# A change to a kernel

A Trainium2 kernel in Tile for eight cores. Each change is traced through the code before it is run; then its result is given, and at the end why.

## The inputs

From the reference program:

~~~python
kernel_name = 'mk_macaron_d2_jaxref_r8_be6ae6'
~~~

The reference program's inputs, by name, type and shape, before any split over the cores:

~~~text
L0_attn_x: bfloat16 [16, 512, 128]
L0_attn_WQ: bfloat16 [128, 128]
L0_attn_WK: bfloat16 [128, 128]
L0_attn_WV: bfloat16 [128, 128]
L0_ffn_Wg: bfloat16 [128, 8]
L0_ffn_bg: bfloat16 [8]
L0_ffn_W1: bfloat16 [8, 128, 512]
L0_ffn_b1: bfloat16 [8, 512]
L0_ffn_W2: bfloat16 [8, 512, 128]
L0_ffn_b2: bfloat16 [8, 128]
L1_attn_W_in: bfloat16 [512, 128]
L1_attn_conv_w1: bfloat16 [256, 4]
L1_attn_conv_b1: bfloat16 [256]
L1_attn_conv_w2: bfloat16 [256, 4]
L1_attn_conv_b2: bfloat16 [256]
L1_attn_conv_gates: bfloat16 [2]
L1_attn_W_x: bfloat16 [96, 256]
L1_attn_W_dt: bfloat16 [256, 64]
L1_attn_b_dt: bfloat16 [256]
L1_attn_A_log: bfloat16 [256, 16]
L1_attn_D_param: bfloat16 [256]
L1_attn_W_out: bfloat16 [128, 256]
L1_ffn_gate_w: bfloat16 [128, 8]
L1_ffn_w1: bfloat16 [8, 128, 512]
L1_ffn_b1: bfloat16 [8, 512]
L1_ffn_w2: bfloat16 [8, 512, 128]
L1_ffn_b2: bfloat16 [8, 128]
L1_ffn_gamma: bfloat16 [128]
L1_ffn_beta: bfloat16 [128]
~~~

## The kernel

This version passes the check below. Parts that the changes do not touch are left out, as marked.

~~~python
import concourse.bass as bass
import concourse.tile as tile
from concourse import mybir
from concourse.masks import make_identity
A = mybir.AluOpType
F = mybir.ActivationFunctionType
AX = mybir.AxisListType
BF = mybir.dt.bfloat16
FH = mybir.dt.float16
F32 = mybir.dt.float32
I32 = mybir.dt.int32
U32 = mybir.dt.uint32
CAP = 2458.0
EPS = 1e-5
NEG = -1.0e30
ALL = [list(range(8))]
def input_shard_spec():
    return {"L0_attn_x": (("core_a", "core_b", "hbm"), None, None)}
def kernel(tc, ins, outs):
    from contextlib import ExitStack
    nc = tc.nc
    V, S, G, PE, SP = nc.vector, nc.scalar, nc.gpsimd, nc.tensor, nc.sync
    out = outs[0]
    es = ExitStack()
    with es:
# ... lines 26 to 33 left out
        ygp = es.enter_context(tc.sbuf_pool(name="ygp", bufs=2))
        mm = es.enter_context(tc.psum_pool(name="mm", bufs=2))
        yp = es.enter_context(tc.psum_pool(name="yp", bufs=2))
        ap_ = es.enter_context(tc.psum_pool(name="ac", bufs=2))
        mp = es.enter_context(tc.psum_pool(name="mp", bufs=2))
        dram = es.enter_context(tc.tile_pool(name="dr", bufs=1, space=bass.MemoryType.DRAM))
        pid = V.partition_id()
        xin = ins["L0_attn_x"]
        xb = [w1p.tile([128, 4, 128], BF, name=f"xk0{h}") for h in range(2)]
        for h in range(2):
            SP.dma_start(out=xb[h][:], in_=xin[h, :, :].rearrange("(p j) d -> p j d", j=4))
        def load(name, shape, ap, dt=BF):
            t = cst.tile(shape, dt, name=name)
            SP.dma_start(out=t[:], in_=ap)
            return t
# ... lines 49 to 53 left out
        b2r = [None, None]
        def load_moe(i, pre, w1, b1, w2, b2):
            W1[i] = cst.tile([128, 8, 512], BF, name=f"W1_{i}")
            W2[i] = cst.tile([128, 8, 4, 128], BF, name=f"W2_{i}")
            b1b[i] = load(f"b1b{i}", [128, 8, 4], ins[b1][:, :].rearrange("e (p c) -> p e c", c=4))
            b2r[i] = cst.tile([32, 4, 128], BF, name=f"b2r{i}")
            G.memset(b2r[i][:], 0.0)
            for q in range(4):
                SP.dma_start(out=W1[i][:, 2 * q : 2 * q + 2, :], in_=ins[w1][2 * q : 2 * q + 2, :, :].rearrange("e d f -> d e f"))
                SP.dma_start(out=W2[i][:, 2 * q : 2 * q + 2, :, :], in_=ins[w2][2 * q : 2 * q + 2, :, :].rearrange("e (p c) d -> p e c d", c=4))
            for j in range(4):
                SP.dma_start(out=b2r[i][8 * j : 8 * j + 8, j, :], in_=ins[b2][:, :])
        load_moe(0, "L0", "L0_ffn_W1", "L0_ffn_b1", "L0_ffn_W2", "L0_ffn_b2")
        WQ = load("WQ", [128, 128], ins["L0_attn_WQ"][:, :])
        WK = load("WK", [128, 128], ins["L0_attn_WK"][:, :])
        WV = load("WV", [128, 128], ins["L0_attn_WV"][:, :])
# ... lines 70 to 83 left out
        idf = cst.tile([128, 128], F32, name="idf")
        make_identity(nc, idf[:])
        idb = cst.tile([128, 128], BF, name="idb")
        idh = cst.tile([128, 128], FH, name="idh")
        G.tensor_copy(out=idb[:], in_=idf[:])
        G.tensor_copy(out=idh[:], in_=idf[:])
        onesb = cst.tile([128, 128], BF, name="onesb")
        G.memset(onesb[:], 1.0)
        U = cst.tile([128, 128], BF, name="U")
        G.affine_select(out=U[:], in_=onesb[:], pattern=[[1, 128]], compare_op=A.is_gt, fill=0.0, base=0, channel_multiplier=-1)
        cmask = cst.tile([128, 128], BF, name="cmask")
        G.memset(cmask[:], 0.0)
        G.affine_select(out=cmask[:], in_=cmask[:], pattern=[[-1, 128]], compare_op=A.is_ge, fill=NEG, base=0, channel_multiplier=1)
        iota8 = cst.tile([128, 8], F32, name="iota8")
        G.iota(iota8[:], pattern=[[1, 8]], base=0, channel_multiplier=0, allow_small_or_imprecise_dtypes=True)
        rtab = cst.tile([128, 16], F32, name="rtab")
        G.memset(rtab[:, 0:8], 1.0)
        G.memset(rtab[:, 8:16], 0.0)
        rlt = cst.tile([128, 8], F32, name="rlt")
        V.tensor_copy(out=rlt[:], in_=rtab[:, bass.ds(8 - pid, 8)])
        def tof(src, shape, name):
            t = cst.tile(shape, F32, name=name)
            G.tensor_copy(out=t[:], in_=src[:])
            return t
# ... lines 108 to 112 left out
        x = [cst.tile([128, 4, 128], F32, name=f"x{h}") for h in range(2)]
        for h in range(2):
            G.tensor_copy(out=x[h][:], in_=xb[h][:])
        def rsqrt(v, n):
            y = wk.tile([128, n], F32, name="rs_y")
            t = wk.tile([128, n], F32, name="rs_t")
            V.tensor_scalar(out=y[:].bitcast(I32), in0=v[:].bitcast(I32), scalar1=1, scalar2=None, op0=A.arith_shift_right)
            V.tensor_scalar(out=y[:].bitcast(I32), in0=y[:].bitcast(I32), scalar1=-1.0, scalar2=float(0x5F3759DF), op0=A.mult, op1=A.add)
            for _ in range(2):
                V.scalar_tensor_tensor(out=t[:], in0=y[:], scalar=-0.5, in1=y[:], op0=A.mult, op1=A.mult)
                V.tensor_tensor(out=t[:], in0=t[:], in1=v[:], op=A.mult)
                V.scalar_tensor_tensor(out=y[:], in0=t[:], scalar=1.5, in1=y[:], op0=A.add, op1=A.mult)
            return y
        epsq = cst.tile([128, 2], F32, name="epsq")
        G.memset(epsq[:, 0:1], EPS)
        G.memset(epsq[:, 1:2], EPS * EPS)
        def ln(h, dt, double=False, act=False, src=None):
            src = x[h] if src is None else src
            st = wk.tile([128, 4, 6], F32, name="ln_st")
            mv = wk.tile([128, 4, 2], F32, name="ln_mv")
# ... lines 133 to 138 left out
            if act:
                r = wk.tile([128, n], F32, name="ln_ra")
                lv = wk.tile([128, n], F32, name="ln_lv")
# ... lines 142 to 145 left out
            else:
                ve = wk.tile([128, n], F32, name=f"ln_ve{n}")
# ... lines 148 to 152 left out
            xn = f2p.tile([128, 4, 128], F32, name="f2k") if dt == F32 else wk.tile([128, 4, 128], dt, name="xnh")
            for j in range(4):
                V.tensor_scalar(out=xn[:, j, :], in0=src[:, j, :], scalar1=mv[:, j, 0:1], scalar2=r[:, j : j + 1], op0=A.subtract, op1=A.mult)
            if double:
                ca = wk.tile([128, 4], F32, name="ln_ca")
                cbv = wk.tile([128, 4], F32, name="ln_cb")
# ... lines 159 to 165 left out
        def residual(h, res):
            ca, cbv = res
            for j in range(4):
                G.tensor_scalar(out=x[h][:, j, :], in0=x[h][:, j, :], scalar1=ca[:, j : j + 1], scalar2=cbv[:, j : j + 1], op0=A.mult, op1=A.add)
        def route(h, xf, i):
            ps = mp.tile([128, 4, 8], F32, name="mps")
            for j in range(4):
                PE.matmul(ps[:, j, :], lhsT=xf[:, j * 128 : (j + 1) * 128], rhs=Wg[i][:], start=True, stop=True)
            yield
            lg = wk.tile([128, 4, 8], F32, name="lg")
            if i == 0:
                V.tensor_tensor(out=lg[:], in0=ps[:], in1=bg0[:].unsqueeze(1).to_broadcast([128, 4, 8]), op=A.add)
            else:
                V.tensor_copy(out=lg[:], in_=ps[:])
            mx = wk.tile([128, 4, 8], F32, name="mx")
            mi = wk.tile([128, 4, 8], U32, name="mi")
            for j in range(4):
                V.max(out=mx[:, j, :], in_=lg[:, j, :])
                V.max_index(out=mi[:, j, :], in_max=mx[:, j, :], in_values=lg[:, j, :])
            yield
            idx = wk.tile([128, 4, 2], F32, name="idx")
            V.tensor_copy(out=idx[:], in_=mi[:, :, 0:2])
            oh = wk.tile([128, 4, 2, 8], BF, name=f"oh{h}")
            for k in range(2):
                V.tensor_tensor(out=oh[:, :, k, :], in0=iota8[:].unsqueeze(1).to_broadcast([128, 4, 8]), in1=idx[:, :, k : k + 1].to_broadcast([128, 4, 8]), op=A.is_equal)
            df = wk.tile([128, 4], F32, name=f"df{h}")
            V.tensor_tensor(out=df[:], in0=mx[:, :, 0], in1=mx[:, :, 1], op=A.subtract)
            yield
            return oh, df
        def halfgates(df):
            th = wk.tile([128, 4], F32, name="th")
            S.activation(th[:], df[:], F.Tanh, scale=0.5)
            g = wk.tile([128, 4, 2], F32, name="g")
            V.tensor_scalar(out=g[:, :, 0], in0=th[:], scalar1=0.25, scalar2=0.25, op0=A.mult, op1=A.add)
            V.tensor_scalar(out=g[:, :, 1], in0=th[:], scalar1=-0.25, scalar2=0.25, op0=A.mult, op1=A.add)
            return g
        def gates(oh, g, h):
            w = wk.tile([128, 4, 8], F32, name=f"w{h}")
            t = wk.tile([128, 4, 8], F32, name="wt")
            V.tensor_tensor(out=w[:], in0=oh[:, :, 0, :], in1=g[:, :, 0:1].to_broadcast([128, 4, 8]), op=A.mult)
            V.tensor_tensor(out=t[:], in0=oh[:, :, 1, :], in1=g[:, :, 1:2].to_broadcast([128, 4, 8]), op=A.mult)
            V.tensor_tensor(out=w[:], in0=w[:], in1=t[:], op=A.add)
            return w
        def gatesT(w, h):
            ps = mp.tile([32, 128], F32, name="mps")
            PE.transpose(ps[:], w[:].rearrange("p j e -> p (j e)"), idf[:])
            wT = wk.tile([32, 128], FH, name=f"wT{h}")
            V.tensor_copy(out=wT[:], in_=ps[:])
            return wT
        def capacity(ohs):
            cps = mp.tile([128, 16], F32, name="mps")
            n = 0
            for h in range(2):
                for j in range(4):
                    PE.matmul(cps[:], lhsT=onesb[:], rhs=ohs[h][:, j, :, :], start=(n == 0), stop=(n == 7))
                    n += 1
            mine = wk.tile([128, 16], F32, name="cmine")
            V.tensor_copy(out=mine[:], in_=cps[:])
            every = wk.tile([128, 8, 16], F32, name="cevery")
            with tc.collective(replica_groups=ALL, shared_outs=[every[:]], sems=1) as cc:
                (recv,) = cc.sems
                inc = cc.remote_dma_broadcast_einops(every[:], mine[:], remote_sem=recv, repeat="R p f -> S p R f")
                cc.wait_inc(recv, 16, acquire=[every[:]])
            pos = []
            for h in range(2):
                pps = mp.tile([128, 4, 16], F32, name="mps")
                seq = []
                for jj in range(4):
                    seq.append((pps[:], U, ohs[h][:, jj, :, :].rearrange("p k e -> p (k e)").unsqueeze(1).to_broadcast([128, 4, 16])))
                if h == 1:
                    for jj in range(4):
                        seq.append((pps[:], onesb, ohs[0][:, jj, :, :].rearrange("p k e -> p (k e)").unsqueeze(1).to_broadcast([128, 4, 16])))
                for jj in range(3):
                    seq.append((pps[:, jj + 1 :, :], idb, ohs[h][:, jj, :, :].rearrange("p k e -> p (k e)").unsqueeze(1).to_broadcast([128, 3 - jj, 16])))
                for q, (o, l, r) in enumerate(seq):
                    PE.matmul(o, lhsT=l[:], rhs=r, start=(q == 0), stop=(q == len(seq) - 1), skip_group_check=True)
                ph = wk.tile([128, 4, 16], F32, name=f"pos{h}")
                V.tensor_copy(out=ph[:], in_=pps[:])
                pos.append(ph)
            em = wk.tile([128, 8, 16], F32, name="em")
            V.tensor_tensor(out=em[:], in0=every[:], in1=rlt[:].unsqueeze(2).to_broadcast([128, 8, 16]), op=A.mult)
            base = wk.tile([128, 16], F32, name="base")
            V.reduce_sum(out=base[:], in_=em[:].rearrange("p r k -> p k r"), axis=AX.X)
            tot = wk.tile([128, 8], F32, name="tot")
            V.reduce_sum(out=tot[:], in_=every[:, :, 0:8].rearrange("p r k -> p k r"), axis=AX.X)
            V.tensor_tensor(out=base[:, 8:16], in0=base[:, 8:16], in1=tot[:], op=A.add)
            thr = wk.tile([128, 16], F32, name="thr")
            V.tensor_scalar(out=thr[:], in0=base[:], scalar1=-1.0, scalar2=CAP, op0=A.mult, op1=A.add)
            res = []
            for h in range(2):
                kp = wk.tile([128, 4, 16], F32, name="kp")
                V.tensor_tensor(out=kp[:], in0=pos[h][:], in1=thr[:].unsqueeze(1).to_broadcast([128, 4, 16]), op=A.is_lt)
                o2 = wk.tile([128, 4, 2, 8], F32, name=f"ohk{h}")
                V.tensor_tensor(out=o2[:].rearrange("p j k e -> p j (k e)"), in0=kp[:], in1=ohs[h][:].rearrange("p j k e -> p j (k e)"), op=A.mult)
                res.append(o2)
            return res
        class Moe:
            def __init__(self, i, h, pool=True, wide=0, yact=False):
                self.yact = yact
                self.i, self.h, self.pool, self.wide = i, h, pool, wide
                self.out = None
                self.hT = {}
                self.acc = self.pend = self.ypend = None
                self.w = None
                self.done1 = self.done2 = 0
            def prep(self, act=False, lnact=False, src=None):
                h, i = self.h, self.i
                self.xT = wk.tile([128, 512], FH, name=f"xT{h}")
                xn, res = yield from ln(h, F32, double=(i == 1), act=lnact, src=src)
                ps = mp.tile([128, 512], F32, name="mps")
                for j in range(4):
                    PE.transpose(ps[:, j * 128 : (j + 1) * 128], xn[:, j, :], idf[:])
                yield
                self.xf = xf = f2p.tile([128, 512], F32, name="f2k")
                if act:
                    if i == 1:
                        S.activation(self.xT[:], ps[:], F.Identity, scale=gaf[:, 0:1], bias=bef[:, 0:1])
                    else:
                        S.copy(self.xT[:], ps[:])
                if i == 1:
                    V.tensor_scalar(out=xf[:], in0=ps[:], scalar1=gaf[:, 0:1], scalar2=bef[:, 0:1], op0=A.mult, op1=A.add)
                else:
                    V.tensor_copy(out=xf[:], in_=ps[:])
                if not act:
                    G.tensor_copy(out=self.xT[:], in_=xf[:])
                if res is not None:
                    residual(h, res)
                yield
            def route(self):
                self.oh, self.df = yield from route(self.h, self.xf, self.i)
            def th(self):
                self.g = halfgates(self.df)
            def gate(self, oh=None):
                self.w = gates(self.oh if oh is None else oh, self.g, self.h)
            def mm1(self, e, c0, c1):
                i = self.i
                if c0 == 0:
                    if self.wide == 2:
                        t = w1p.tile([128, 4, 512], FH, name=f"{'BC'[e // 4]}b{e % 4}")
                        self.hT[e] = [t[:, 0:2, :], t[:, 2:4, :]]
                    elif self.wide == 1 and e >= 6:
                        self.hT[e] = [dap.tile([128, 2, 512], FH, name="dA")[:] for _ in range(2)]
                    else:
                        t = htp.tile([128, 4, 512], FH, name="hT")
                        self.hT[e] = [t[:, 0:2, :], t[:, 2:4, :]]
                hT = self.hT[e]
                for c in range(c0, c1):
                    ps = mm.tile([128, 512], F32, name="mm1")
                    PE.matmul(ps[:], lhsT=W1[i][:, e, c::4], rhs=self.xT[:], start=True, stop=True)
                    S.activation(hT[c // 2][:, c % 2, :], ps[:], F.Gelu if i == 1 else F.Gelu_apprx_tanh, bias=b1[i][:, e, c : c + 1])
            def mm2(self, e, j0, j1):
                i, h = self.i, self.h
                hT = self.hT[e]
                if j0 == 0:
                    self.y = yp.tile([128, 4, 128], F32, name="y")
                y = self.y
                for j in range(j0, j1):
                    for c in range(4):
                        PE.matmul(y[:, j, :], lhsT=hT[c // 2][:, c % 2, j * 128 : (j + 1) * 128], rhs=W2[i][:, e, c, :], start=(c == 0), stop=(c == 3))
                if j1 == 4:
                    del self.hT[e]
                    self.ypend = (e, y)
            def gate_y(self):
                if self.ypend and self.w is not None:
                    e, y = self.ypend
                    self.ypend = None
                    yg = ygp.tile([128, 4, 128], FH, name="yg")
                    if self.yact:
                        for j in range(4):
                            S.activation(yg[:, j, :], y[:, j, :], F.Copy, scale=self.w[:, j, e : e + 1])
                    else:
                        V.tensor_tensor(out=yg[:], in0=y[:], in1=self.w[:, :, e : e + 1].to_broadcast([128, 4, 128]), op=A.mult)
                    self.pend = (e, yg)
                    if e == (5 if self.pool else 1):
                        self.wT = gatesT(self.w, self.h)
            def flush(self):
                if self.pend:
                    e, yg = self.pend
                    self.pend = None
                    first = 6 if self.pool else 2
                    if e < first:
                        self.last = G.tensor_tensor(out=x[self.h][:], in0=x[self.h][:], in1=yg[:], op=A.add)
                        return
                    if e == first:
                        self.acc = ap_.tile([128, 4, 128], F32, name="acc")
                        PE.matmul(self.acc[:], lhsT=self.wT[:], rhs=b2r[self.i][:], start=True, stop=False, skip_group_check=True)
                    PE.matmul(self.acc[:], lhsT=idh[:], rhs=yg[:], start=False, stop=(e == 7), skip_group_check=True)
            def finish(self):
                self.gate_y()
                self.flush()
                if self.out is None:
                    V.tensor_tensor(out=x[self.h][:], in0=x[self.h][:], in1=self.acc[:], op=A.add)
                else:
                    for u in range(2):
                        V.tensor_tensor(out=self.out[u][:].rearrange("p (j d) -> p j d", j=2), in0=x[self.h][:, 2 * u : 2 * u + 2, :], in1=self.acc[:, 2 * u : 2 * u + 2, :], op=A.add)
        fifo = []
        cur = [None]
        def half1(m):
            e, k = m.done1 // 2, m.done1 % 2
            m.mm1(e, 2 * k, 2 * k + 2)
            m.done1 += 1
            fifo.append((m, e, k))
        def pick(m, pri, early):
            cand = fifo if cur[0] is None else [t for t in fifo if t[0] is cur[0]]
            if cur[0] is None and pri is not None:
                cand = [t for t in fifo if t[0] is pri] + [t for t in fifo if t[0] is not pri]
            for t in cand:
                q, e, k = t
                if (q.w is None and not early) or q.done1 < 2 * e + 2 or (q is m and q.done1 == 2 * e + 2):
                    if pri is None:
                        return None
                    continue
                fifo.remove(t)
                cur[0] = q if k == 0 else None
                return t
            return None
        def tick(m=None, side=None, n=1, fast=False, lagj=0, pri=None, early=False):
            first, second = [], []
            if m is not None and m.done1 < 16:
                e, k = m.done1 // 2, m.done1 % 2
                first = [(e, 2 * k), (e, 2 * k + 1)]
                m.done1 += 1
            for _ in range(2 if (len(fifo) > 4 or m is None or fast) else 1):
                t = pick(m, pri, early)
                if t is None:
                    break
                second += [(t[0], t[1], 2 * t[2]), (t[0], t[1], 2 * t[2] + 1)]
            if first:
                fifo.append((m, first[0][0], first[0][1] // 2))
            per = (len(second) + 1) // 2 if first else len(second)
            for u in range(2):
                if first:
                    m.mm1(first[u][0], first[u][1], first[u][1] + 1)
                for q, e, j in second[u * per : (u + 1) * per]:
                    q.mm2(e, j, j + 1)
                    if j == lagj:
                        q.gate_y()
                    if j == lagj + 1:
                        q.flush()
                    if j == 3 and e == 7:
                        q.finish()
            if side is not None:
                for _ in range(n):
                    next(side, None)
        def drain(m, side=None, n=1):
            while any(q is m for q, _, _ in fifo):
                tick(None, side, n)
        C, vaug, pT = {}, [], []
        def setup_attn():
            mps_ = mp.tile([128, 128], F32, name="mps")
            PE.matmul(mps_[:], lhsT=WQ[:], rhs=WK[:], start=True, stop=True)
            Mqk = C['Mqk'] = cst.tile([128, 128], FH, name="Mqk")
            V.tensor_copy(out=Mqk[:], in_=mps_[:])
            wtp = mp.tile([128, 128], BF, name="mps")
            PE.transpose(wtp[:], WV[:], idb[:])
            WVT = C['WVT'] = cst.tile([128, 128], BF, name="WVT")
            V.tensor_copy(out=WVT[:], in_=wtp[:])
            vaug[:] = [cst.tile([128, 4, 130], FH, name="vaug")] * 2
            pT[:] = [cst.tile([128, 4, 512], FH, name="pT")] * 2
            G.memset(vaug[0][:], 1.0)
            G.memset(pT[0][:], 0.0)
        def xT_nat(h, name, act=False):
            xn, _ = yield from ln(h, FH)
            ps = mp.tile([128, 512], FH, name="mps")
            for j in range(4):
                PE.transpose(ps[:, j * 128 : (j + 1) * 128], xn[:, j, :], idh[:])
            yield
            xT = wk.tile([128, 512], FH, name=name)
# ... lines 434 to 439 left out
        def attn_a(h, st):
            xT = yield from xT_nat(h, "xTn")
            qps = mp.tile([128, 512], F32, name="mps")
            PE.matmul(qps[:], lhsT=C["Mqk"][:], rhs=xT[:], start=True, stop=True)
            qT = hp.tile([128, 512], FH, name="hs")
            V.tensor_scalar(out=qT[:], in0=qps[:], scalar1=float(128.0**-0.5), scalar2=None, op0=A.mult)
            yield
            nm = wk.tile([128, 4], F32, name="snm")
            m4 = wk.tile([128, 4], F32, name="sm")
            st["ss"], st["nm"] = [], nm
            for i in range(4):
                n = (i + 1) * 128
                sp_ = mp.tile([128, 512], F32, name="mps")
                PE.matmul(sp_[:, 0:n], lhsT=qT[:, i * 128 : n], rhs=xT[:, 0:n], start=True, stop=False, skip_group_check=True)
                PE.matmul(sp_[:, i * 128 : n], lhsT=idb[:], rhs=cmask[:], start=False, stop=True, skip_group_check=True)
                z = hp.tile([128, 512], BF, name="db")
                V.tensor_scalar(out=z[:, 0:n], in0=sp_[:, 0:n], scalar1=0.0, scalar2=NEG, op0=A.is_equal, op1=A.mult)
                s = f2p.tile([128, 512], F32, name="f2k")
# ... lines 458 to 461 left out
            vps = mp.tile([128, 4, 128], F32, name="mps")
# ... lines 463 to 466 left out
        def attn_b(h, st):
            ps = []
            for i in range(4):
                n = (i + 1) * 128
                p = dap.tile([128, 512], FH, name="dA")
# ... lines 472 to 474 left out
            for i in range(4):
                n = (i + 1) * 128
                p = ps[i]
                tp = mp.tile([128, 4, 128], FH, name="mps")
# ... lines 479 to 482 left out
            for jj in range(2):
                ops = mp.tile([128, 2, 130], F32, name="mps")
# ... lines 485 to 488 left out
                ri = wk.tile([128, 2], F32, name="ri")
# ... lines 490 to 494 left out
        def setup_mamba():
# ... lines 496 to 500 left out
            dg = cst.tile([128, 2, 2, 4, 128], BF, name="dg")
# ... lines 502 to 505 left out
            dD = cst.tile([128, 2, 128], BF, name="dD")
# ... lines 507 to 509 left out
            WinT = cst.tile([128, 4, 128], BF, name="WinT")
            tp = mp.tile([128, 4, 128], BF, name="mps")
# ... lines 512 to 514 left out
            WxT = cst.tile([128, 2, 96], BF, name="WxT")
            tp = mp.tile([128, 2, 96], BF, name="mps")
# ... lines 517 to 519 left out
            WdtT = cst.tile([64, 2, 128], BF, name="WdtT")
            tp = mp.tile([64, 2, 128], BF, name="mps")
# ... lines 522 to 524 left out
            WoT = cst.tile([128, 2, 128], BF, name="WoT")
            tp = mp.tile([128, 2, 128], BF, name="mps")
# ... lines 527 to 530 left out
            An = cst.tile([128, 2, 16], F32, name="An")
# ... lines 532 to 534 left out
            gm = cst.tile([128, 2], F32, name="gm")
            gmx = cst.tile([128, 1], F32, name="gmx")
# ... lines 537 to 539 left out
            gs = cst.tile([128, 1], F32, name="gs")
# ... lines 541 to 544 left out
            r["xpad"] = [[cst.tile([128, 518], FH, name=f"xpad{h}{c}") for c in range(2)] for h in range(2)]
# ... lines 546 to 549 left out
        bcd = [dram.tile([32, 512], FH, name=f"bcd{h}") for h in range(2)]
        def evac(act, o, i):
            if act:
                S.copy(o, i)
            else:
                V.tensor_copy(out=o, in_=i)
        def mamba_1(h, r, m, act=False):
            m["xT"] = yield from xT_nat(h, "xTn", act)
            yield
            for c in range(2):
                ps = mp.tile([128, 512], F32, name="mps")
                PE.matmul(ps[:], lhsT=r["WinT"][:, c, :], rhs=m["xT"][:], start=True, stop=True)
                evac(act, r["xpad"][h][c][:, 6:518], ps[:])
                yield
        def mamba_2(h, r, m):
            m["xc"], m["zs"], m["xk"] = [], [], []
            for c in range(2):
                xk = []
                for k in range(2):
                    ps = mp.tile([128, 512], F32, name="mps")
                    for j in range(4):
                        o = 6 - (3 - j) * (k + 1)
                        PE.matmul(ps[:], lhsT=r["dg"][:, k, c, j, :], rhs=r["xpad"][h][c][:, o : o + 512], start=(j == 0), stop=(j == 3))
                    t = w1p.tile([128, 512], FH, name=f"xk{k}{c}")
                    S.activation(t[:], ps[:], F.Silu, bias=r["cbf"][k][:, c : c + 1])
                    xk.append(t)
                m["xk"].append(xk)
            for c in range(2):
                ps = mp.tile([128, 512], F32, name="mps")
                PE.matmul(ps[:], lhsT=r["WinT"][:, 2 + c, :], rhs=m["xT"][:], start=True, stop=True)
                z = wk.tile([128, 512], FH, name=f"zs{c}")
                S.activation(z[:], ps[:], F.Silu)
                m["zs"].append(z)
        def mamba_3(h, r, m, act=False):
            for c in range(2):
                xk = m["xk"][c]
                xcc = wk.tile([128, 512], FH, name=f"xc{c}")
                V.tensor_scalar(out=xcc[:], in0=xk[0][:], scalar1=r["gm"][:, 0:1], scalar2=None, op0=A.mult)
                V.scalar_tensor_tensor(out=xcc[:], in0=xk[1][:], scalar=r["gm"][:, 1:2], in1=xcc[:], op0=A.mult, op1=A.add)
                m["xc"].append(xcc)
                yield
            ps = mp.tile([96, 512], F32, name="mps")
            for c in range(2):
                PE.matmul(ps[:], lhsT=r["WxT"][:, c, :], rhs=m["xc"][c][:], start=(c == 0), stop=(c == 1))
            bc = w1p.tile([96, 512], FH, name="bc")
            evac(act, bc[64:96, :], ps[64:96, :])
            SP.dma_start(out=bcd[h][:], in_=bc[64:96, :])
            evac(act, bc[0:64, :], ps[0:64, :])
            m["dtl"] = bc[0:64, :]
            yield
            m["Bb"] = [w1p.tile([128, 4, 512], FH, name=f"Bb{q}") for q in range(4)]
            m["Cb"] = [w1p.tile([128, 4, 512], FH, name=f"Cb{q}") for q in range(4)]
            for q in range(4):
                SP.dma_start(out=m["Bb"][q][:], in_=bcd[h][4 * q : 4 * q + 4, :].partition_broadcast(128))
                SP.dma_start(out=m["Cb"][q][:], in_=bcd[h][16 + 4 * q : 20 + 4 * q, :].partition_broadcast(128))
            yield
        def mamba_4(h, r, m):
            m["dls"], m["dxs"], m["yz"] = [], [], []
            for c in range(2):
                ps = mp.tile([128, 512], F32, name="mps")
                PE.matmul(ps[:], lhsT=r["WdtT"][:, c, :], rhs=m["dtl"], start=True, stop=True)
                dl = wk.tile([128, 512], F32, name=f"dl{c}")
                S.activation(dl[:], ps[:], F.Softplus, bias=r["bdtf"][:, c : c + 1])
                dx = wk.tile([128, 512], BF, name=f"dx{c}")
                G.tensor_tensor(out=dx[:], in0=dl[:], in1=m["xc"][c][:], op=A.mult)
                m["dls"].append(dl)
                m["dxs"].append(dx)
        def scan_a(r, m, q):
            c, n = q // 8, (q % 8) * 2
            dA = dap.tile([128, 2, 512], BF, name="dA")
            for q2 in range(2):
                S.activation(dA[:, q2, :], m["dls"][c][:], F.Exp, scale=r["An"][:, c, n + q2 : n + q2 + 1])
            m.setdefault("dA", {})[q] = dA
        late = []
        def scan_late():
            while late:
                late.pop(0)()
        def scan_b(r, m, q, direct=False):
            c, n = q // 8, (q % 8) * 2
            if n == 0:
                m[f"yps{c}"] = ap_.tile([128, 512], F32, name="acc")
                PE.matmul(m[f"yps{c}"][:], lhsT=r["dD"][:, c, :], rhs=m["xc"][c][:], start=True, stop=False)
            yps = m[f"yps{c}"]
            dA = m["dA"].pop(q)
            db = hp.tile([128, 2, 512], BF, name="db")
            if direct:
                for q2 in range(2):
                    ps = mp.tile([128, 512], F32, name="mps")
                    for c2 in range(2):
                        PE.matmul(ps[:], lhsT=r["WxT"][:, c2, 64 + n + q2 : 65 + n + q2].to_broadcast([128, 128]), rhs=m["xc"][c2][:], start=(c2 == 0), stop=(c2 == 1))
                    V.tensor_tensor(out=db[:, q2, :], in0=ps[:], in1=m["dxs"][c][:], op=A.mult)
            else:
                G.tensor_tensor(out=db[:], in0=m["dxs"][c][:].unsqueeze(1).to_broadcast([128, 2, 512]), in1=m["Bb"][n // 4][:, n % 4 : n % 4 + 2, :], op=A.mult)
            hs = hp.tile([128, 2, 512], BF, name="hs")
            for q2 in range(2):
                V.tensor_tensor_scan(out=hs[:, q2, :], data0=dA[:, q2, :], data1=db[:, q2, :], initial=0.0, op0=A.mult, op1=A.add)
                if q2 == 0:
                    scan_late()
            def cmul():
                hc = hcp.tile([128, 2, 512], BF, name="hc")
                (G if q % 3 == 1 else V).tensor_tensor(out=hc[:], in0=hs[:], in1=m["Cb"][n // 4][:, n % 4 : n % 4 + 2, :], op=A.mult)
                for q2 in range(2):
                    PE.matmul(yps[:], lhsT=idb[:], rhs=hc[:, q2, :], start=False, stop=(n + q2 == 15))
            late.append(cmul)
        def scan_end(m, c):
            t = w1p.tile([128, 512], BF, name=f"yz{c}")
            V.tensor_tensor(out=t[:], in0=m[f"yps{c}"][:], in1=m["zs"][c][:], op=A.mult)
            m["yz"].append(t)
        def mamba_b(h, r, m):
            ops = mp.tile([128, 4, 128], F32, name="mps")
            for j in range(4):
                for c in range(2):
                    PE.matmul(ops[:, j, :], lhsT=m["yz"][c][:, j::4], rhs=r["WoT"][:, c, :], start=(c == 0), stop=(c == 1))
            V.tensor_tensor(out=x[h][:], in0=ops[:], in1=x[h][:], op=A.add)
        def send(m, last):
            h = m.h
            for u in range(2):
                if last:
                    every = w1p.tile([128, 8, 256], BF, name=f"Bb{u}")
                else:
                    every = htp.tile([128, 8, 256], BF, name="hT")
                with tc.collective(replica_groups=ALL, shared_outs=[every[:]], sems=1) as cc:
                    (recv,) = cc.sems
                    cc.remote_dma_broadcast_einops(every[:], m.out[u][:], remote_sem=recv, repeat="R p f -> S p R f")
                    cc.wait_inc(recv, 16, acquire=[every[:]])
                SP.dma_start(
                    out=out[:, :, :].rearrange("(r b) (p j) d -> b p r j d", b=2, j=4)[h, :, :, 2 * u : 2 * u + 2, :].rearrange("p r j d -> p r (j d)"),
                    in_=every[:],
                )
        def run(*gens):
            gens = list(gens)
            while gens:
                for g in list(gens):
                    if next(g, gens) is gens:
                        gens.remove(g)
        def chain(*gens):
            for g in gens:
                yield from g
        def attention(h, st):
            yield from attn_a(h, st)
        warm = cst.tile([128, 1], F32, name="warm")
        V.memset(warm[:], 0.0)
        ACT, PEE, DVE = mybir.EngineType.Activation, mybir.EngineType.PE, mybir.EngineType.DVE
        A0, A1 = Moe(0, 0), Moe(0, 1)
        B0, B1 = Moe(0, 0, wide=2), Moe(0, 1, wide=1)
        C0, C1 = Moe(1, 0), Moe(1, 1, pool=False)
        D0, D1 = Moe(1, 0, pool=False, yact=True), Moe(1, 1)
        for m in (D0, D1):
            m.out = [wk.tile([128, 256], BF, name=f"omine{u}") for u in range(2)]
        with tc.manual_schedule(engines={ACT}):
            with tc.manual_schedule(engines={PEE}):
                S.activation(warm[:], warm[:], F.Gelu_apprx_tanh)
                run(A0.prep(act=True, src=xb[0]), A1.prep(act=True, src=xb[1]))
                p = chain(A0.route(), A1.route())
                for _ in range(3):
                    tick(A0, p, 3)
                run(p)
                A0.th()
                A1.th()
                ohk = capacity([A0.oh, A1.oh])
                for _ in range(5):
                    half1(A0)
                A0.gate(ohk[0])
                A1.gate(ohk[1])
                while A0.done1 < 16:
                    tick(A0, fast=True)
                while any(q is A0 for q, _, _ in fifo):
                    tick(None)
                    tick(A1, fast=True)
            if True:
                setup_attn()
                st = {}
                p = attn_a(0, st)
                for _ in range(9):
                    tick(A1, p, 1)
                run(p)
                p = chain(attn_b(0, st), B0.prep(act=True))
                next(p)
                while A1.done1 < 16:
                    tick(A1, p, 2, fast=True)
                run(p)
                drain(A1)
                st1 = {}
                p = chain(attn_a(1, st1), B0.route())
                for _ in range(11):
                    tick(B0, p, 1)
                run(p)
                with tc.issue_after(A1.last.ins if hasattr(A1.last, 'ins') else A1.last):
                    r = setup_mamba()
                p = attn_b(1, st1)
                next(p)
                while B0.done1 < 16:
                    tick(B0, p, 2)
                run(p)
            with tc.manual_schedule(engines={PEE}):
                run(chain(B1.prep(act=True), B1.route()))
                B0.th()
                B1.th()
                half1(B1)
                ohk = capacity([B0.oh, B1.oh])
                half1(B1)
                half1(B1)
                B0.gate(ohk[0])
                B1.gate(ohk[1])
                n = 0
                while any(q is B0 for q, _, _ in fifo):
                    tick(B1 if n % 2 else None, pri=B0)
                    n += 1
                p = chain(C0.prep(act=True), C0.route())
                while B1.done1 < 16:
                    tick(B1, p, 1)
                for _ in range(6):
                    next(p, None)
                tick(C0, p, 2, pri=C0)
                tick(C0, p, 2, pri=C0)
                run(p)
                C0.th()
                C0.gate()
                p = chain(C1.prep(), C1.route())
                while C0.done1 < 16:
                    tick(C0, None if any(q is B1 for q, _, _ in fifo) else p, 1, pri=C0)
                while any(q is B1 for q, _, _ in fifo):
                    tick(None, pri=B1)
                run(p)
                C1.th()
                C1.gate()
                while any(q is C0 for q, _, _ in fifo):
                    tick(C1, pri=C0)
            if True:
                m0, m1 = {}, {}
                p = mamba_1(0, r, m0)
                while C1.done1 < 16:
                    tick(C1, p, 1)
                run(p)
                mamba_2(0, r, m0)
                drain(C1)
                run(mamba_3(0, r, m0), mamba_1(1, r, m1))
                mamba_4(0, r, m0)
                for q in range(4):
                    scan_a(r, m0, q)
                mamba_2(1, r, m1)
            with tc.manual_schedule(engines={DVE}):
                for q in range(3):
                    scan_a(r, m0, q + 4)
                    scan_b(r, m0, q, direct=(q < 2))
                p = mamba_3(1, r, m1, True)
                scan_b(r, m0, 3)
                next(p)
                scan_b(r, m0, 4)
                next(p)
                scan_a(r, m0, 7)
                run(p)
                scan_a(r, m0, 8)
                scan_a(r, m0, 9)
                mamba_4(1, r, m1)
                scan_b(r, m0, 5)
                scan_b(r, m0, 6)
                scan_a(r, m0, 10)
                scan_b(r, m0, 7)
                scan_a(r, m0, 11)
                scan_b(r, m0, 8)
                scan_end(m0, 0)
                for q in range(9, 16):
                    if q + 3 < 16:
                        scan_a(r, m0, q + 3)
                    else:
                        scan_a(r, m1, q - 13)
                    scan_b(r, m0, q)
                scan_a(r, m1, 3)
                scan_b(r, m1, 0)
                scan_end(m0, 1)
                scan_a(r, m1, 4)
                scan_b(r, m1, 1)
                mamba_b(0, r, m0)
                scan_a(r, m1, 5)
                scan_a(r, m1, 6)
                p = chain(D0.prep(act=True), D0.route())
                next(p), next(p), next(p), next(p)
                scan_b(r, m1, 2)
                scan_a(r, m1, 7)
                next(p), next(p)
                scan_a(r, m1, 8)
                scan_b(r, m1, 3)
                next(p)
                scan_a(r, m1, 9)
                scan_b(r, m1, 4)
                next(p)
                tick(D0)
                tick(D0)
                scan_b(r, m1, 5)
                run(p)
                tick(D0)
                D0.th()
                tick(D0)
                scan_b(r, m1, 6)
                D0.gate()
                tick(D0, lagj=2)
                tick(D0, lagj=2)
                scan_b(r, m1, 7)
                tick(D0, lagj=2)
                tick(D0, lagj=2)
                scan_b(r, m1, 8)
                scan_end(m1, 0)
                scan_a(r, m1, 10)
                scan_a(r, m1, 11)
                scan_a(r, m1, 12)
                scan_b(r, m1, 9)
                for q in range(10, 13):
                    tick(D0, lagj=2)
                    tick(D0, lagj=2)
                    scan_b(r, m1, q)
                scan_a(r, m1, 13)
                scan_a(r, m1, 14)
                scan_a(r, m1, 15)
                scan_b(r, m1, 13)
                while D0.done1 < 16:
                    tick(D0, lagj=2)
                scan_b(r, m1, 14)
                while any(q is D0 for q, _, _ in fifo):
                    if len(fifo) <= 2 and late:
                        scan_b(r, m1, 15)
                        scan_late()
                        scan_end(m1, 1)
                        mamba_b(1, r, m1)
                    tick(None, lagj=2)
                send(D0, False)
                run(D1.prep(act=True))
                p = D1.route()
                for _ in range(4):
                    tick(D1, p, 1)
                run(p)
                D1.th()
                D1.gate()
                while D1.done1 < 16:
                    tick(D1, fast=True)
                drain(D1)
                send(D1, True)
~~~

## The check

Each version is built for the chip and then run in the instruction-level simulator with its race detector on. The run must end, and the outputs must be finite and agree with the reference within bounds. A version can fail by a data race, a semaphore race, a deadlock, NaN or inf, wrong values, a read of memory that it has not written, or a refusal by the build. The simulator fills memory that was never written with NaN and refuses most reads of bytes that still belong to an earlier tile. Tile gives a tile its slot at its first write; tiles of one tag take their slots in the order in which the code first writes them, while other ready work may be reordered; a deadlock over slots is found when the kernel is built.

## Change 1, to the kernel above

~~~diff
--- before.py
+++ after.py
@@ -265,7 +265,8 @@
                 self.i, self.h, self.pool, self.wide = i, h, pool, wide
                 self.out = None
                 self.hT = {}
-                self.acc = self.pend = self.ypend = None
+                self.acc = None
+                self.pend, self.ypend = [], []
                 self.w = None
                 self.done1 = self.done2 = 0
             def prep(self, act=False, lnact=False, src=None):
@@ -317,39 +318,39 @@
                 i, h = self.i, self.h
                 hT = self.hT[e]
                 if j0 == 0:
-                    self.y = yp.tile([128, 4, 128], F32, name="y")
+                    if self.w is None and len(self.ypend) >= 2:
+                        self.y = ap_.tile([128, 4, 128], F32, name="acc")
+                    else:
+                        self.y = yp.tile([128, 4, 128], F32, name="y")
                 y = self.y
                 for j in range(j0, j1):
                     for c in range(4):
                         PE.matmul(y[:, j, :], lhsT=hT[c // 2][:, c % 2, j * 128 : (j + 1) * 128], rhs=W2[i][:, e, c, :], start=(c == 0), stop=(c == 3))
                 if j1 == 4:
                     del self.hT[e]
-                    self.ypend = (e, y)
+                    self.ypend.append((e, y))
             def gate_y(self):
-                if self.ypend and self.w is not None:
-                    e, y = self.ypend
-                    self.ypend = None
+                while self.ypend and self.w is not None:
+                    e, y = self.ypend.pop(0)
                     yg = ygp.tile([128, 4, 128], FH, name="yg")
-                    if self.yact:
-                        for j in range(4):
-                            S.activation(yg[:, j, :], y[:, j, :], F.Copy, scale=self.w[:, j, e : e + 1])
-                    else:
-                        V.tensor_tensor(out=yg[:], in0=y[:], in1=self.w[:, :, e : e + 1].to_broadcast([128, 4, 128]), op=A.mult)
-                    self.pend = (e, yg)
-                    if e == (5 if self.pool else 1):
+                    V.tensor_tensor(out=yg[:], in0=y[:], in1=self.w[:, :, e : e + 1].to_broadcast([128, 4, 128]), op=A.mult)
+                    self.pend.append((e, yg))
+                    if e == (5 if self.pool else 2):
                         self.wT = gatesT(self.w, self.h)
+                    if self.ypend:
+                        self.flush()
             def flush(self):
-                if self.pend:
-                    e, yg = self.pend
-                    self.pend = None
-                    first = 6 if self.pool else 2
+                while self.pend:
+                    e, yg = self.pend.pop(0)
+                    first = 6 if self.pool else 0
                     if e < first:
                         self.last = G.tensor_tensor(out=x[self.h][:], in0=x[self.h][:], in1=yg[:], op=A.add)
-                        return
+                        continue
                     if e == first:
                         self.acc = ap_.tile([128, 4, 128], F32, name="acc")
-                        PE.matmul(self.acc[:], lhsT=self.wT[:], rhs=b2r[self.i][:], start=True, stop=False, skip_group_check=True)
-                    PE.matmul(self.acc[:], lhsT=idh[:], rhs=yg[:], start=False, stop=(e == 7), skip_group_check=True)
+                    PE.matmul(self.acc[:], lhsT=idh[:], rhs=yg[:], start=(e == first), stop=(e == 7), skip_group_check=True)
+                    if e == 6:
+                        PE.matmul(self.acc[:], lhsT=self.wT[:], rhs=b2r[self.i][:], start=False, stop=False, skip_group_check=True)
             def finish(self):
                 self.gate_y()
                 self.flush()
@@ -369,9 +370,13 @@
             cand = fifo if cur[0] is None else [t for t in fifo if t[0] is cur[0]]
             if cur[0] is None and pri is not None:
                 cand = [t for t in fifo if t[0] is pri] + [t for t in fifo if t[0] is not pri]
+            seen = set()
             for t in cand:
                 q, e, k = t
-                if (q.w is None and not early) or q.done1 < 2 * e + 2 or (q is m and q.done1 == 2 * e + 2):
+                if id(q) in seen:
+                    continue
+                seen.add(id(q))
+                if (q.w is None and not early) or (q.w is None and k == 0 and len(q.ypend) >= (4 if q.pool else 3)) or q.done1 < 2 * e + 2 or (q is m and q.done1 == 2 * e + 2):
                     if pri is None:
                         return None
                     continue
@@ -634,7 +639,7 @@
             db = hp.tile([128, 2, 512], BF, name="db")
             if direct:
                 for q2 in range(2):
-                    ps = mp.tile([128, 512], F32, name="mps")
+                    ps = mm.tile([128, 512], F32, name="mm1")
                     for c2 in range(2):
                         PE.matmul(ps[:], lhsT=r["WxT"][:, c2, 64 + n + q2 : 65 + n + q2].to_broadcast([128, 128]), rhs=m["xc"][c2][:], start=(c2 == 0), stop=(c2 == 1))
                     V.tensor_tensor(out=db[:, q2, :], in0=ps[:], in1=m["dxs"][c][:], op=A.mult)
@@ -691,9 +696,9 @@
         V.memset(warm[:], 0.0)
         ACT, PEE, DVE = mybir.EngineType.Activation, mybir.EngineType.PE, mybir.EngineType.DVE
         A0, A1 = Moe(0, 0), Moe(0, 1)
-        B0, B1 = Moe(0, 0, wide=2), Moe(0, 1, wide=1)
+        B0, B1 = Moe(0, 0, pool=False, wide=2), Moe(0, 1, wide=1)
         C0, C1 = Moe(1, 0), Moe(1, 1, pool=False)
-        D0, D1 = Moe(1, 0, pool=False, yact=True), Moe(1, 1)
+        D0, D1 = Moe(1, 0, pool=False), Moe(1, 1)
         for m in (D0, D1):
             m.out = [wk.tile([128, 256], BF, name=f"omine{u}") for u in range(2)]
         with tc.manual_schedule(engines={ACT}):
@@ -707,10 +712,14 @@
                 A0.th()
                 A1.th()
                 ohk = capacity([A0.oh, A1.oh])
-                for _ in range(5):
-                    half1(A0)
+                for _ in range(2):
+                    tick(A0, early=True)
+                for _ in range(2):
+                    tick(A0, early=True, fast=True)
                 A0.gate(ohk[0])
                 A1.gate(ohk[1])
+                A0.gate_y()
+                A0.flush()
                 while A0.done1 < 16:
                     tick(A0, fast=True)
                 while any(q is A0 for q, _, _ in fifo):
@@ -743,14 +752,22 @@
                 run(p)
             with tc.manual_schedule(engines={PEE}):
                 run(chain(B1.prep(act=True), B1.route()))
+                half1(B1)
                 B0.th()
                 B1.th()
+                for _ in range(2):
+                    tick(None, early=True, pri=B0)
+                ohk = capacity([B0.oh, B1.oh])
                 half1(B1)
-                ohk = capacity([B0.oh, B1.oh])
+                tick(None, early=True, pri=B0)
+                half1(B1)
+                tick(None, early=True, pri=B0)
                 half1(B1)
                 half1(B1)
                 B0.gate(ohk[0])
                 B1.gate(ohk[1])
+                B0.gate_y()
+                B0.flush()
                 n = 0
                 while any(q is B0 for q, _, _ in fifo):
                     tick(B1 if n % 2 else None, pri=B0)
@@ -783,96 +800,86 @@
                 run(p)
                 mamba_2(0, r, m0)
                 drain(C1)
-                run(mamba_3(0, r, m0), mamba_1(1, r, m1))
+                run(mamba_3(0, r, m0))
                 mamba_4(0, r, m0)
-                for q in range(4):
-                    scan_a(r, m0, q)
+                ne = [0]
+                def exps(upto):
+                    while ne[0] <= min(upto, 31):
+                        scan_a(r, (m0, m1)[ne[0] // 16], ne[0] % 16)
+                        ne[0] += 1
+                def step(g, **kw):
+                    scan_b(r, (m0, m1)[g // 16], g % 16, **kw)
+                run(mamba_1(1, r, m1))
+                exps(3)
                 mamba_2(1, r, m1)
             with tc.manual_schedule(engines={DVE}):
-                for q in range(3):
-                    scan_a(r, m0, q + 4)
-                    scan_b(r, m0, q, direct=(q < 2))
+                exps(6)
+                step(0, direct=True)
+                exps(7)
+                step(1, direct=True)
+                exps(8)
+                step(2)
                 p = mamba_3(1, r, m1, True)
-                scan_b(r, m0, 3)
                 next(p)
-                scan_b(r, m0, 4)
+                exps(9)
+                step(3)
                 next(p)
-                scan_a(r, m0, 7)
-                run(p)
-                scan_a(r, m0, 8)
-                scan_a(r, m0, 9)
+                step(4)
+                run(p)
+                exps(11)
+                step(5)
+                step(6)
                 mamba_4(1, r, m1)
-                scan_b(r, m0, 5)
-                scan_b(r, m0, 6)
-                scan_a(r, m0, 10)
-                scan_b(r, m0, 7)
-                scan_a(r, m0, 11)
-                scan_b(r, m0, 8)
-                scan_end(m0, 0)
-                for q in range(9, 16):
-                    if q + 3 < 16:
-                        scan_a(r, m0, q + 3)
-                    else:
-                        scan_a(r, m1, q - 13)
-                    scan_b(r, m0, q)
-                scan_a(r, m1, 3)
-                scan_b(r, m1, 0)
+                for g in range(7, 17):
+                    exps(g + 7)
+                    step(g)
+                    if g == 8:
+                        scan_end(m0, 0)
                 scan_end(m0, 1)
-                scan_a(r, m1, 4)
-                scan_b(r, m1, 1)
+                exps(24)
+                step(17)
                 mamba_b(0, r, m0)
-                scan_a(r, m1, 5)
-                scan_a(r, m1, 6)
+                exps(25)
                 p = chain(D0.prep(act=True), D0.route())
                 next(p), next(p), next(p), next(p)
-                scan_b(r, m1, 2)
-                scan_a(r, m1, 7)
+                step(18)
                 next(p), next(p)
-                scan_a(r, m1, 8)
-                scan_b(r, m1, 3)
-                next(p)
-                scan_a(r, m1, 9)
-                scan_b(r, m1, 4)
+                exps(26)
+                step(19)
                 next(p)
                 tick(D0)
                 tick(D0)
-                scan_b(r, m1, 5)
+                step(20)
                 run(p)
                 tick(D0)
                 D0.th()
                 tick(D0)
-                scan_b(r, m1, 6)
+                tick(D0)
+                step(21)
                 D0.gate()
-                tick(D0, lagj=2)
-                tick(D0, lagj=2)
-                scan_b(r, m1, 7)
-                tick(D0, lagj=2)
-                tick(D0, lagj=2)
-                scan_b(r, m1, 8)
-                scan_end(m1, 0)
-                scan_a(r, m1, 10)
-                scan_a(r, m1, 11)
-                scan_a(r, m1, 12)
-                scan_b(r, m1, 9)
-                for q in range(10, 13):
+                for g in range(22, 26):
                     tick(D0, lagj=2)
                     tick(D0, lagj=2)
-                    scan_b(r, m1, q)
-                scan_a(r, m1, 13)
-                scan_a(r, m1, 14)
-                scan_a(r, m1, 15)
-                scan_b(r, m1, 13)
+                    tick(D0, lagj=2) if D0.done1 < 16 else None
+                    step(g)
+                    if g == 24:
+                        scan_end(m1, 0)
                 while D0.done1 < 16:
                     tick(D0, lagj=2)
-                scan_b(r, m1, 14)
+                exps(31)
+                g = 26
                 while any(q is D0 for q, _, _ in fifo):
-                    if len(fifo) <= 2 and late:
-                        scan_b(r, m1, 15)
-                        scan_late()
-                        scan_end(m1, 1)
-                        mamba_b(1, r, m1)
+                    if g < 31:
+                        step(g)
+                        g += 1
                     tick(None, lagj=2)
+                while g < 32:
+                    step(g)
+                    g += 1
                 send(D0, False)
+                scan_late()
+                scan_end(m1, 1)
+                mamba_b(1, r, m1)
                 run(D1.prep(act=True))
                 p = D1.route()
                 for _ in range(4):
~~~

### Trace

1. The diff, in order.
- `Moe.__init__`: `pend` and `ypend` become lists.
- `mm2`: `y` comes from `ap_` (tag `acc`) when `w` is None and two results are pending, else from `yp` (2 slots).
- `gate_y`: loops over `ypend`, always gates on VectorE, builds `wT` at e=5 (pool) or e=2, and flushes between entries.
- `flush`: loops; `first` is 6 or 0; the bias matmul moves behind e=6.
- `pick`: a `seen` set and a limit of 4 or 3 ungated results.
- `scan_b`: the direct `ps` moves from tag `mps` to tag `mm1`.
- B0 becomes `pool=False`; D0 loses `yact`.
- Phases A and B get `early=True` ticks.
- The mamba phase gets `exps`/`step`, so `dA` runs further ahead, and `send(D0)` precedes `mamba_b(1)`.

2. Accumulation group. For pool=False, e=0 runs `start=(e == first)`, e=1..5 accumulate, e=6 accumulates and then adds `wT`×`b2r`, and e=7 stops. For pool, e=6 starts, the bias follows, and e=7 stops. Both matmuls write the whole [128,4,128] fp32 tile, 2048 bytes, one bank. The Trainium skill states that a first_mm matmul overwrites its output and later ones add where bits are set, so bias-second gives the same sum. `wT` is made at e=5 or e=2, before e=6. No product is lost.

3. Phase A. Three plain ticks leave A0.done1=3 and fifo (0,0),(0,1),(1,0), with no pick because `w` is None.
- Early tick 1: done1=4, picks (0,0), y0 in `yp`.
- Tick 2: done1=5, picks (0,1), `ypend` length 1.
- Fast tick 3: done1=6, picks (1,0),(1,1), length 2.
- Fast tick 4: done1=7, picks (2,0),(2,1); length 2 sends y2 to `acc`; length 3.
`gate_y` then gates e0 and flushes it, does the same for e1, and gates e2; the explicit `A0.flush()` takes e2. Each is added to `x[0]` once by GpSimd. No `yg` waits for a third `ygp` slot, since each flush is emitted before the next but one. The next tick has done1=8, where (3,0) meets `q.done1 == 2 * e + 2` and is refused; at done1=9 it goes. At e=6 A0.acc takes the other `acc` slot.

4. Phase B slots. The fifo holds 16 B0 entries and (B1,0,0). The first two early ticks do B0 e0 and e1, filling both `yp` slots. After `capacity` the third does B0 e2 in `acc`. At the fourth, B0 has three ungated results, so (3,0) is refused; `seen` skips the rest of B0 and (B1,0,0),(B1,0,1) are taken, with B1.done1=3 ≥ 2. B1's `ypend` is empty, so its y asks for `yp`, both of whose slots B0 holds. Does PE, in manual order here, lock?

5. The release is VectorE's `yg` of B0 e0, emitted later in code. It needs `w`, hence `ohk`, hence the `capacity` matmuls, which precede the blocked matmul on PE, and the tanh, which precedes the later gelus on ACT. VectorE is not manual in this block, so `B0.gate` and `yg` e0 can run while PE stands. That frees B1's slot; `yg` e1 frees the other. `yg` e2 waits for the flush of e0, which PE reaches after B1 e0. No edge returns to the blocked matmul.

6. B1 e0 then holds one `yp` slot until B1 e1, because `B1.gate_y()` is not called here. B0 e3 takes the other. B0 e4 j=0 needs e3 released; `gate_y` of e3 is emitted after that matmul, yet on VectorE it depends only on y3, `w` and a `ygp` slot whose user (e1) was flushed earlier on PE. So e4 proceeds, and e5..e7 repeat this. B0.acc takes the `acc` slot beside y2. B1 e1 later gets the slot of B0 e7, gated by `finish`. Slower, but finite.

7. Later `acc` order is B1, C0, C1, m0 yps0, m0 yps1, m1 yps0, D0, m1 yps1, D1. C1.acc opens at e0, while C0 has priority until it drains, so two slots suffice. m1 yps0 (g=16) needs `scan_end(m0, 0)`, after step 8. D0.acc comes with the flush of e0 after step 21, needing `scan_end(m0, 1)`, after step 16. m1 yps1 at g=24 asks while m1 yps0 awaits the late product of 23 and `scan_end(m1, 0)`, both later in code. PE is not manual in this block, the scans of step 24 do not read yps1, and q=7 puts the late multiply on GpSimd. The slot frees.

8. Scan indexing. `ne` covers 0..31 once: 0..3, then up to 6, 7, 8, 9, 11, then g+7 up to 23, then 24, 25, 26, 31. `exps(16)` occurs at g=9, after `mamba_4(1)` made m1's `dls`. Every step finds its `dA`: step 25 has 26 ready, and 26..31 follow `exps(31)`. `late` empties one step behind; the 31st product is run by the explicit `scan_late()` before `scan_end(m1, 1)`. If the D0 loop ends early, `while g < 32` finishes the steps.

9. `dA` depth. Up to eight are live: 7..14 before step 7 and 19..26 before step 19. The `dap` line is among those left out. With fewer slots ACT, in manual order, stalls at an exp until an older step's scan. Where would VectorE, also manual, need ACT work behind it? `D0.th()` puts the tanh behind exp 26 and `halfgates` on VectorE before step 21. With B slots exp 26 needs step 26−B done, so 5 would close a cycle. The printed old order kept at most five live, and attention and B1 need four at a time, so neither proves six. The depth is unseen; a constant window of eight fits a pool of eight, but this stays open.

10. Mamba order. `mamba_1(1)` after `mamba_3(0)` touches `xpad` of h=1 and a new `xTn`; m0's `xT` was last read in `mamba_2(0)`. The direct `ps` is [128,512] fp32, one bank, same shape as `mm1` tiles, evacuated by VectorE: legal. The `hc`, `yz` and `Bb` reads keep their order, and `mamba_b(0)` reads `yz` before m1 overwrites those names.

11. D0 tail. Five ticks precede `D0.gate()`; three per step for g=22..25 bring done1 to 16, with `tick` guarding overflow. `finish` writes `out` before `send(D0, False)`; moving the send ahead of `mamba_b(1)` touches only D0's output and two `hT` tiles, while `x[1]` is complete before `D1.prep`. `A1.last` still exists, A1 being pool=True; D0's VectorE gating multiplies by the same `w`.

12. Weighing: the sums, first reads and slot orders on printed lines close. The riskiest printed access is B1 e0's `yp` tile, closed by the free VectorE running `yg[...] = y * w` for B0 e0. What remains is the hidden `dap` depth, where a deadlock is possible but not shown. The forecast is a pass.

Verdict before the run: it passes the check (chance of passing: 72 in 100).

### Result

The version passed the check.

## Why change 1 passed

A near version deadlocked:

~~~text
concourse.bass_interp.DeadlockException: Deadlock detected!
Tile acc_1769 (needed by I-1770, InstMatmult from kernel.py::351) is waiting for a slot of tag 'acc' (without tag= or offset=, a tile's tag is its name) of pool 'ac' (bufs=2); all of that tag's slots are held by acc_1703, acc_1727.
Tile yg_1774 (needed by I-1775, InstTensorTensor from kernel.py::336) is waiting for a slot of tag 'yg' (without tag= or offset=, a tile's tag is its name) of pool 'ygp' (bufs=2); all of that tag's slots are held by yg_1767, yg_1771.
If the tiles on a line above must be live at the same time, raise bufs= for their tag or give some of them another tag.
[cut]
~~~

From that version to this one:

~~~diff
--- before.py
+++ after.py
@@ -371,7 +371,11 @@
             if cur[0] is None and pri is not None:
                 cand = [t for t in fifo if t[0] is pri] + [t for t in fifo if t[0] is not pri]
+            seen = set()
             for t in cand:
                 q, e, k = t
-                if (q.w is None and not early) or q.done1 < 2 * e + 2 or (q is m and q.done1 == 2 * e + 2):
+                if id(q) in seen:
+                    continue
+                seen.add(id(q))
+                if (q.w is None and not early) or (q.w is None and k == 0 and len(q.ypend) >= (4 if q.pool else 3)) or q.done1 < 2 * e + 2 or (q is m and q.done1 == 2 * e + 2):
                     if pri is None:
                         return None
~~~

The tightest place is tag `acc`, two slots, in the B0 early phase. With `w` None, `mm2` puts a third and later ungated `y` in `ap_` (`len(self.ypend) >= 2`), and B0 now has `first = 6 if self.pool else 0`, so its first flush needs an `acc` slot as well.

Four early ticks run with `pri=B0`. The new term `q.w is None and k == 0 and len(q.ypend) >= (4 if q.pool else 3)` refuses B0 e3 at the fourth, so only y2 sits in `acc` and the accumulator takes the other slot. `seen` then keeps (3,1) from being picked without its (3,0); the tick takes B1 e0.

Without these lines the fourth tick runs B0 e3 and both slots hold y2 and y3, likely `acc_1703` and `acc_1727`. The flush of e0 wants `acc_1769`. y2 is freed only by its own gating, `yg_1774`, which waits for a `yg` slot; `yg_1767` and `yg_1771`, likely e0 and e1, are freed only by flush matmuls that need the accumulator. That closes the circle.

That a slot returns only after its tile's last access is Tile's rule; the message shows the two waiting tiles and the holders of their slots. The limit is 4 for a pool Moe because its flushes before e=6 go to GpSimd and need no `acc`.

On a chip. No chip run of this version is shown, and a pass in the simulator leaves that open.

The trace in hindsight. The forecast was right. Step 4 decided it, with the refusal of (3,0) at three ungated results, and step 6 closed it: "B0.acc takes the `acc` slot beside y2". Neither step says that one more early result would have filled the tag.

Step 9 is false in "kept at most five live": the old order reaches six, m1 indices 3 to 8, when `scan_a(r, m1, 8)` precedes `scan_b(r, m1, 3)`, and again 4 to 9. Its eight for the new order recounts correctly. Step 11 is wrong in "three per step for g=22..25": from done1=5 the steps run three, three, three and two ticks, and at g=25 the third is skipped by the printed `if D0.done1 < 16`; done1 still reaches 16.

Step 9 rested on the left-out `dap` line. The pass settles that the real depth causes no deadlock here; it does not reveal the depth.

To carry over. When ungated results borrow slots of the accumulator's tag, and those slots are freed only behind the flush that opens the accumulator, count the borrowed tiles plus that accumulator; with the tags and `bufs=` left as they are, the early issue must stop while one slot is still free.
